# A separate slot schedule for the last step's output projection, layer norms and final residual

A Trainium2 kernel in raw Bass, reviewed for correctness before it was run.

## The reference

~~~python
import numpy as np
import jax
import jax.numpy as jnp
def _softmax(x, axis=-1):
    return jax.nn.softmax(x, axis=axis)
def _gelu(x):
    return jax.nn.gelu(x, approximate=True)
def _silu(x):
    return jax.nn.silu(x)
def _sigmoid(x):
    return jax.nn.sigmoid(x)
def _layernorm(x, axis=-1, eps=1e-05):
    m = jnp.mean(x, axis=axis, keepdims=True)
    v = jnp.var(x, axis=axis, keepdims=True)
    return (x - m) / jnp.sqrt(v + eps)
def _scatter_add(tgt, idx, src, axis=0):
    return tgt.at[idx].add(src)
def _segment_sum(src, seg, n):
    return jax.ops.segment_sum(src, seg, n)
kernel_name = 'mk_sandwich_d1_jaxref_r2_f86633'
def setup_inputs(seed: int=0):
    np.random.seed(seed)
    _w = jnp.asarray
    def _L0_attn_setup():
        import jax, jax.numpy as jnp
        import numpy as np
        DIM = 512
        HEADS = 16
        HEAD_DIM = DIM // HEADS
        WINDOW = 256
        NEG = -1000000000.0
        def _sliding_window_attn(x, Wq, bq, Wk, bk, Wv, bv, Wo, bo):
            B, S, D = x.shape
            H, hd, W = (HEADS, HEAD_DIM, WINDOW)
            nb = S // W
            def proj(Wp, bp):
                y = x @ Wp.T + bp
                return y.reshape(B, S, H, hd).transpose(0, 2, 1, 3)
            q = proj(Wq, bq)
            k = proj(Wk, bk)
            v = proj(Wv, bv)
            scale = hd ** (-0.5)
            qb = q.reshape(B, H, nb, W, hd)
            def window_kv(t):
                pad = jnp.concatenate([jnp.zeros((B, H, W, hd), t.dtype), t], axis=2)
                prev = pad[:, :, :S].reshape(B, H, nb, W, hd)
                cur = t.reshape(B, H, nb, W, hd)
                return jnp.concatenate([prev, cur], axis=3)
            kw = window_kv(k)
            vw = window_kv(v)
            scores = jnp.einsum('bhnqd,bhnkd->bhnqk', qb, kw) * scale
            t = jnp.arange(2 * W)
            s_ = jnp.arange(W)[:, None]
            n = jnp.arange(nb)[:, None, None]
            valid = (t <= s_ + W) & (t >= s_ + 1) & (n * W - W + t >= 0)
            scores = jnp.where(valid, scores, NEG)
            attn = jax.nn.softmax(scores, axis=-1)
            out = jnp.einsum('bhnqk,bhnkd->bhnqd', attn, vw)
            out = out.reshape(B, H, S, hd).transpose(0, 2, 1, 3).reshape(B, S, D)
            return out @ Wo.T + bo
        key = jax.random.key(seed)
        ks = jax.random.split(key, 9)
        s = 1.0 / np.sqrt(DIM)
        inp = {'x': jax.random.normal(ks[0], (2, 2048, DIM), dtype=jnp.float32)}
        for i, name in enumerate(['q', 'k', 'v', 'o']):
            inp[f'W{name}'] = jax.random.uniform(ks[1 + 2 * i], (DIM, DIM), jnp.float32, -s, s)
            inp[f'b{name}'] = jax.random.uniform(ks[2 + 2 * i], (DIM,), jnp.float32, -s, s)
        return inp
    _L0_attn_in = _L0_attn_setup()
    def _L0_ffn_setup():
        import jax, jax.numpy as jnp
        import numpy as np
        def _bitlinear(x, w_latent):
            scale = jax.lax.stop_gradient(jnp.clip(jnp.mean(jnp.abs(w_latent), axis=1, keepdims=True), 1e-05, None))
            tern = jnp.clip(jnp.round(w_latent / scale), -1.0, 1.0)
            w = w_latent + jax.lax.stop_gradient(tern - w_latent)
            return x @ (w * scale).T
        key = jax.random.key(seed)
        ks = jax.random.split(key, 6)
        dim, hidden, rank = (512, 2048, 16)
        B, S = (4, 2048)
        x = jax.random.normal(ks[0], (B, S, dim), dtype=jnp.float32)
        w_fc = 0.02 * jax.random.normal(ks[1], (hidden, dim), dtype=jnp.float32)
        w_proj = 0.02 * jax.random.normal(ks[2], (dim, hidden), dtype=jnp.float32)
        u = 0.02 * jax.random.normal(ks[3], (hidden, rank), dtype=jnp.float32)
        v = 0.02 * jax.random.normal(ks[4], (rank, dim), dtype=jnp.float32)
        fast_b = jax.random.normal(ks[5], (rank, rank), dtype=jnp.float32)
        gate = jnp.float32(0.05)
        return {'x': x, 'fast_b': fast_b, 'w_fc': w_fc, 'w_proj': w_proj, 'u': u, 'v': v, 'gate': gate}
    _L0_ffn_in = _L0_ffn_setup()
    _d = {'L0_attn_x': _L0_attn_in['x'], 'L0_attn_Wq': _L0_attn_in['Wq'], 'L0_attn_bq': _L0_attn_in['bq'], 'L0_attn_Wk': _L0_attn_in['Wk'], 'L0_attn_bk': _L0_attn_in['bk'], 'L0_attn_Wv': _L0_attn_in['Wv'], 'L0_attn_bv': _L0_attn_in['bv'], 'L0_attn_Wo': _L0_attn_in['Wo'], 'L0_attn_bo': _L0_attn_in['bo'], 'L0_ffn_fast_b': _L0_ffn_in['fast_b'], 'L0_ffn_w_fc': _L0_ffn_in['w_fc'], 'L0_ffn_w_proj': _L0_ffn_in['w_proj'], 'L0_ffn_u': _L0_ffn_in['u'], 'L0_ffn_v': _L0_ffn_in['v'], 'L0_ffn_gate': _L0_ffn_in['gate']}
    _x0 = _d['L0_attn_x']
    _d['L0_attn_x'] = jax.random.normal(jax.random.fold_in(jax.random.key(seed), 1), (8, 1024, 512), dtype=_x0.dtype)
    del _x0
    return _d
def reference(L0_attn_x, L0_attn_Wq, L0_attn_bq, L0_attn_Wk, L0_attn_bk, L0_attn_Wv, L0_attn_bv, L0_attn_Wo, L0_attn_bo, L0_ffn_fast_b, L0_ffn_w_fc, L0_ffn_w_proj, L0_ffn_u, L0_ffn_v, L0_ffn_gate):
    def _L0_attn_ref(x, Wq, bq, Wk, bk, Wv, bv, Wo, bo):
        import jax, jax.numpy as jnp
        import numpy as np
        DIM = 512
        HEADS = 16
        HEAD_DIM = DIM // HEADS
        WINDOW = 256
        NEG = -1000000000.0
        def _sliding_window_attn(x, Wq, bq, Wk, bk, Wv, bv, Wo, bo):
            B, S, D = x.shape
            H, hd, W = (HEADS, HEAD_DIM, WINDOW)
            nb = S // W
            def proj(Wp, bp):
                y = x @ Wp.T + bp
                return y.reshape(B, S, H, hd).transpose(0, 2, 1, 3)
            q = proj(Wq, bq)
            k = proj(Wk, bk)
            v = proj(Wv, bv)
            scale = hd ** (-0.5)
            qb = q.reshape(B, H, nb, W, hd)
            def window_kv(t):
                pad = jnp.concatenate([jnp.zeros((B, H, W, hd), t.dtype), t], axis=2)
                prev = pad[:, :, :S].reshape(B, H, nb, W, hd)
                cur = t.reshape(B, H, nb, W, hd)
                return jnp.concatenate([prev, cur], axis=3)
            kw = window_kv(k)
            vw = window_kv(v)
            scores = jnp.einsum('bhnqd,bhnkd->bhnqk', qb, kw) * scale
            t = jnp.arange(2 * W)
            s_ = jnp.arange(W)[:, None]
            n = jnp.arange(nb)[:, None, None]
            valid = (t <= s_ + W) & (t >= s_ + 1) & (n * W - W + t >= 0)
            scores = jnp.where(valid, scores, NEG)
            attn = jax.nn.softmax(scores, axis=-1)
            out = jnp.einsum('bhnqk,bhnkd->bhnqd', attn, vw)
            out = out.reshape(B, H, S, hd).transpose(0, 2, 1, 3).reshape(B, S, D)
            return out @ Wo.T + bo
        return _sliding_window_attn(x, Wq, bq, Wk, bk, Wv, bv, Wo, bo)
    def _L0_ffn_ref(x, fast_b, w_fc, w_proj, u, v, gate):
        import jax, jax.numpy as jnp
        import numpy as np
        def _bitlinear(x, w_latent):
            scale = jax.lax.stop_gradient(jnp.clip(jnp.mean(jnp.abs(w_latent), axis=1, keepdims=True), 1e-05, None))
            tern = jnp.clip(jnp.round(w_latent / scale), -1.0, 1.0)
            w = w_latent + jax.lax.stop_gradient(tern - w_latent)
            return x @ (w * scale).T
        h = _bitlinear(x, w_fc) + gate * (x @ v.T @ fast_b.T @ u.T)
        r = jnp.maximum(h, 0.0)
        return _bitlinear(r * r, w_proj)
    x = L0_attn_x
    x = x + _layernorm(_L0_attn_ref(_layernorm(x, axis=-1), L0_attn_Wq, L0_attn_bq, L0_attn_Wk, L0_attn_bk, L0_attn_Wv, L0_attn_bv, L0_attn_Wo, L0_attn_bo), axis=-1)
    x = x + _layernorm(_L0_ffn_ref(_layernorm(x, axis=-1), L0_ffn_fast_b, L0_ffn_w_fc, L0_ffn_w_proj, L0_ffn_u, L0_ffn_v, L0_ffn_gate), axis=-1)
    return x
_drawn_inputs = setup_inputs
def setup_inputs(seed=0):
    import zlib
    import numpy as np
    out = dict(_drawn_inputs(seed))
    spreads = {}
    factors = {'L0_attn_bq': 7.414,
     'L0_attn_bk': 8.0,
     'L0_ffn_fast_b': 3.788,
     'L0_ffn_u': 3.802,
     'L0_ffn_v': 3.367}
    for name, (base, spread) in spreads.items():
        noise = np.random.default_rng([zlib.crc32(name.encode()), seed]).standard_normal(out[name].shape)
        drawn = base * np.exp(spread * noise) if base else spread * noise
        out[name] = jnp.asarray(drawn.astype(out[name].dtype))
    for name, factor in factors.items():
        out[name] = (out[name] * factor).astype(out[name].dtype)
    return out
~~~

## The kernel before

This version passed the check below.

Parts that the change does not touch are left out, as marked.

~~~python
from contextlib import ExitStack
import concourse.bass as bass
from concourse import mybir
P = 128
BATCH, SEQ, D = 8, 1024, 512
HEADS, HD = 16, 32
HIDDEN, RANK = 2048, 16
WINDOW = 256
STEP = 256
TILES = STEP // P
PER_SEQ = SEQ // STEP
NSTEP = BATCH * PER_SEQ
KD = D // P
KH = HIDDEN // P
GROUP = P // HD
NGROUP = HEADS // GROUP
SLOTS = NGROUP * TILES * GROUP
NKC = WINDOW // P + 1
WIN = NKC * P
RING = 2 * STEP
ST = 3 * HD
HALF = GROUP * TILES // 2
KAPPA = 2.0 ** 15
QK_BITS = 11
LR = 6 * RANK
EXP_LN_SET = "natural_log_exp_and_others"
EPS = 1e-5
XS = 2.0 ** 11
NEG = -1e38
F32, F16, BF16, U32 = mybir.dt.float32, mybir.dt.float16, mybir.dt.bfloat16, mybir.dt.uint32
ALU, ACT, AX = mybir.AluOpType, mybir.ActivationFunctionType, mybir.AxisListType
NAT_SLOT, XT_SLOT = {22: 0}, {39: 0}
A_STATS, STAT_OUT, STAT_IN = {36: 0, 38: 1}, {41: 0}, {44: 0}
A_NORM, A_SPLIT = {46: 0, 48: 1}, {50: 0, 52: 1}
QK_SLOT = {25: (0, 0), 29: (0, 1), 31: (1, 0), 33: (1, 1), 39: (2, 0), 41: (2, 1), 47: (3, 0), 49: (3, 1)}
V_SLOT = {36: (0, 0), 37: (0, 1), 43: (1, 0), 45: (1, 1)}
STACK_SLOT = {21: 0, 29: 1, 37: 2, 44: 3}
XR_SLOT = {19: 0, 20: 1}
WO_SLOT = {18: (0, 0), 19: (0, 1), 21: (1, 0), 23: (1, 1)}
Y_NORM, B_STATS, B_NORM = {23: 0, 27: 1}, {26: 0, 30: 1}, {28: 0, 32: 1}
Z_SLOT = {40: 0}
FF1_SLOT = {44 + 2 * m: m for m in range(8)}
FF2_PIECES = 4
FF2_SLOT = {59: (0, 0), 60: (0, 1), 62: (0, 2), 64: (0, 3), 66: (1, 0), 67: (1, 1), 70: (1, 2), 74: (1, 3)}
PIECES = 8
QK_EARLY = ({25: (0, 0), 26: (0, 1), 27: (1, 0), 28: (1, 1), 29: (2, 0), 30: (2, 1), 62: (3, 0), 63: (3, 1)},
            {40: (0, 0), 41: (0, 1), 42: (1, 0), 43: (1, 1), 44: (2, 0), 45: (2, 1), 46: (3, 0), 47: (3, 1)})
V_EARLY = ({68: (0, 0), 69: (0, 1), 70: (1, 0), 71: (1, 1)}, {48: (0, 0), 49: (0, 1), 50: (1, 0), 51: (1, 1)})
FIRST_STACK = {35: 0, 37: 1, 39: 2, 73: 3}
SECOND_STATS, SECOND_ROWS, SECOND_TURN, SECOND_HI, SECOND_LO = {30: 1}, {31: 1}, {32: 1}, {33: 1}, {36: 1}
VALUE_MAX, VALUE_TURN, VALUE_SCALE, VALUE_HI, VALUE_LO, VALUE_CONSTS = {28: 2}, {31: 2}, {33: 2}, {39: 2}, {62: 2}, {66: 2}
WO_MAX, WO_TURN, WO_SCALE, WO_HI, WO_LO = {74: 3}, {79: 3}, {79: 3}, {82: 3}, {85: 3}
PIECE_SLOT = {60: 0, 64: 1, 71: 2, 75: 3, 81: 4, 86: 5, 91: 6, 100: 7}
PIECE_LOAD = {64: 2, 65: 3, 66: 4, 80: 5, 84: 6, 95: 7}
LATE_LOADS, KEY_REST = {38: 0}, {30: 1}
CONST_SLOT = {86: 0, 89: 1, 91: 2, 92: 3, 93: 4, 94: 5, 113: 6, 115: 7}
BEGIN, DRAIN = -2, 3
LAG_EXP, LAG_PARTS, LAG_SHIFT, LAG_PLACE = 1, 2, 4, 5
LAG_T, LAG_TEXP, LAG_MASK, LAG_PV, LAG_OT_HI, LAG_OT_LO = 12, 13, 14, 16, 17, 18
def need(eng, sem, value):
    if isinstance(value, int) and value <= 0:
        return
    eng.wait_ge(sem, value)
# ... lines 64 to 66 left out
    eng.wait_ge(consts, 1)
    eng.wait_ge(sem, value)
class Iteration:
    def __init__(self, t, p):
        self.t, self.p = t, p
    def has(self, k):
        return not isinstance(self.t, int) or 0 <= self.t + k < NSTEP
    def step(self, k):
        return self.t + k, (self.p + k) % PER_SEQ
def run_iterations(eng, body):
    for t in range(BEGIN, NSTEP + DRAIN):
        body(Iteration(t, t % PER_SEQ))
def due(it, table, slot, lag, base, early=None, late=0):
    for back in range(3):
        if it.has(base - back):
            t, p = it.step(base - back)
            at = slot - lag + back * SLOTS
            entry = early[t].get(at - late) if early and t < 2 else table.get(at)
            if entry is not None:
                yield t, p, entry
def prologue(it, table, slot, lag):
    entry = table.get((it.t - BEGIN) * SLOTS + slot - lag)
    if entry is not None:
        yield entry
def lagged(it, slot, lag):
    j = slot - lag
    back = 0 if j >= 0 else 1
    return (it.has(-back), *it.step(-back), j + back * SLOTS)
def block_of(j):
    return j // (TILES * GROUP), j // GROUP % TILES, j % GROUP
def tile_of(p, i):
    hg, half, r = i // (2 * GROUP), i // GROUP % 2, i % GROUP
    if p:
        return hg, half, r, i
    return (hg, half, r, hg * GROUP + r) if half else None
def tiles_before(t, p):
    return t * 28 - (0, 12, 8, 4)[p]
def tiles_through(t, p, hg):
    if isinstance(t, int) and t < 0:
        return 0
    return tiles_before(t, p) + tile_of(p, 2 * GROUP * hg + 2 * GROUP - 1)[3] + 1
def group_of(tile):
    seq, n = divmod(tile, 112)
    p, n = (0, 2 * n) if n < 16 else (1 + (n - 16) // 32, (n - 16) % 32)
    return (seq * PER_SEQ + p) * NGROUP + n // (2 * GROUP)
def key_chunks(p, qc):
    c = p * TILES + qc
    return [(i, c - NKC + 1 + i) for i in range(NKC) if c - NKC + 1 + i >= 0]
def steps(nc, A, W, out):
    with ExitStack() as ctx:
        def sb(name, shape, dt):
            return ctx.enter_context(nc.sbuf_tensor(name, shape, dt))
        def bank(name):
            return ctx.enter_context(nc.psum_tensor(name, [P, 512], F32))
        def sem(name):
            return ctx.enter_context(nc.semaphore(name))
# ... lines 123 to 131 left out
        V = sb("V", [P, SEQ // P, D], F32)
        NSM, NPT = 3, 12
# ... lines 134 to 142 left out
        PT = sb("PT", [P, NPT, 3, P], F32)
        OT = sb("OT", [P, 2, NGROUP, STEP], F16)
        yb = sb("yb", [P, TILES, D], F32)
        x1 = sb("x1", [P, 2, TILES, D], F32)
        x2T = sb("x2T", [P, 2, KD, STEP], F16)
        z_h, z_m, z6 = (sb(n, [LR, STEP], BF16) for n in ("z_h", "z_m", "z6"))
        z_r = sb("z_r", [LR, STEP], F32)
        r32, sq32 = sb("r32", [P, 2, 2 * STEP], F32), sb("sq32", [P, 2, 2 * STEP], F32)
        r2 = sb("r2", [P, 2, KH, STEP], F16)
        yc = yb
        lnst = sb("lnst", [P, 4, 6], F32)
        lnmv = sb("lnmv", [P, 4, 2], F32)
        lnve = sb("lnve", [P, 4, 1], F32)
        lnrs = sb("lnrs", [P, 4, 2], F32)
        rows_hop = nc.dram_tensor("rows_hop", (2, STEP, 2), F32, kind="Internal").ap()
        x2_hop = nc.dram_tensor("x2_hop", (2, TILES, P, D), F32, kind="Internal").ap()
        qk_hop = nc.dram_tensor("qk_hop", (NGROUP, P, 4 * STEP), F16, kind="Internal").ap()
# ... lines 160 to 215 left out
        M = {n: sem(n) for n in names}
# ... lines 217 to 225 left out
        NA = 6
        NC = 3
        NF = 5
# ... lines 229 to 255 left out
        def _(sp):
# ... lines 257 to 280 left out
            def x2_in(t, i):
                sp.wait_ge(M[f"x2_out{i}"], (t + 1) * GROUP * 16)
                need(sp, M["r2_lo"], t * (KH // 2) - 1 + i if t else 0)
                sp.dma_start(r32[:, i], x2_hop[t % 2, i]).then_inc(M[f"x2_in{i}"], 16)
            def weights():
# ... lines 286 to 325 left out
                                     pieces[:, :, j]).then_inc(M[f"stacked{hg}"], 16)
            def body(it):
                for s in range(SLOTS):
                    ok, t, p, j = lagged(it, s, LAG_SHIFT)
                    if ok and j % 8 == 7:
                        place_shift(t, p, j // 8)
                    for t, p, _ in due(it, STAT_IN, s, 0, 3):
                        if t > 1:
                            rows_in(t)
                    for t, p, _ in due(it, STAT_OUT, s, 0, 3):
                        if t > 1:
                            rows_out(t)
                    for t, p, i in due(it, B_NORM, s, 4, -1):
                        x2_in(t, i)
                    for t, p, i in due(it, B_NORM, s, 2, -1):
                        x2_out(t, i)
                    for t, p, _ in due(it, XT_SLOT, s, 0, 3):
                        if t > 1:
                            load_turned(t)
                    for t, p, _ in due(it, NAT_SLOT, s, 0, 3):
                        if t > 2:
                            load_natural(t)
                    for hg in prologue(it, FIRST_STACK, s, 0):
                        stack(0, 0, hg)
                    for _ in prologue(it, LATE_LOADS, s, 0):
                        late_loads()
                    for t, p, (hg, w) in due(it, QK_SLOT, s, 4, 2, QK_EARLY, 3):
# ... lines 353 to 357 left out
                    for t, p, (i, piece) in due(it, FF2_SLOT, s, 6, -1):
                        if piece == FF2_PIECES - 1:
                            sp.wait_ge(M["c_out"], t * TILES + i + 1)
                            sp.dma_start(xrow(out, t, i), yc[:, i, :]).then_inc(M[f"stored{i}"], 16)
                    for t, p, i in due(it, XR_SLOT, s, 0, -1):
                        if t == 0:
                            sp.wait_ge(M["u_block"], 2)
                        need(sp, M["c_out"], (t - 2) * TILES + i + 1)
                        sp.dma_start(x1[:, p % 2, i, :], xrow(A["x"], t, i)).then_inc(M[f"xr_in{i}"], 16)
            weights()
            run_iterations(sp, body)
            for i in range(TILES):
                sp.wait_ge(M[f"stored{i}"], 16 * NSTEP)
        @block.tensor
        def _(pe):
# ... lines 373 to 405 left out
            def turn_factors(h):
                pe.wait_ge(M["u_ready"], 1)
                if h == 0:
                    pe.wait_ge(M["pool_ready"], 4)
                    pe.wait_ge(M["max_read"], 5)
                else:
                    pe.wait_ge(M["u_back"], 1)
                for j in range(8):
# ... lines 414 to 460 left out
            def weighted_values(t, p, hg):
                last = tile_of(p, 8 * hg + 2 * GROUP - 1)[3]
                pe.wait_ge(M["T_masked"], tiles_before(t, p) + last + 1)
                need(pe, M["OT_lo"], t * NGROUP + hg)
                if t == 0 and hg == 0:
# ... lines 466 to 535 left out
            def hidden(t, m):
                b = m % 2
                if t == 0 and m == 0:
                    pe.wait_ge(M["f_back"], 4 * PIECES)
                    pe.wait_ge(M["u_back"], 2)
                    pe.wait_ge(M["s2_done"], 1)
                need(pe, M[f"F_free{b}"], t * NF + m // 2)
                for half in range(2):
                    mc = 2 * m + half
                    for k in range(KD):
                        for part in range(2):
                            pe.matmul(Fb[b][:, half * STEP:(half + 1) * STEP],
                                      W["t1"][:, mc, k, :], x2T[:, part, k, :],
                                      start=(half == 0 and k == 0 and part == 0), stop=False,
                                      skip_group_check=True)
            def hidden_low_rank(t, m):
# ... lines 552 to 559 left out
            def ff_out(t, i, q):
# ... lines 561 to 567 left out
                for m in range(q * KH // FF2_PIECES, (q + 1) * KH // FF2_PIECES):
                    for part in range(2):
                        mm = pe.matmul(o[:, :], r2[:, part, m, i * P:(i + 1) * P], W["t2"][:, m, :],
                                       start=(m == 0 and part == 0), stop=(m == KH - 1 and part == 1),
                                       skip_group_check=True)
                if q == FF2_PIECES - 1:
                    mm.then_inc(M[f"F_full{i}"], 1)
            def body(it):
                for s in range(SLOTS):
# ... lines 577 to 595 left out
                    ok, t, p, i = lagged(it, s, LAG_PV)
                    if ok and i % 8 == 7:
                        weighted_values(t, p, i // 8)
                    for t, p, m in due(it, FF1_SLOT, s, 1, -1):
                        hidden_low_rank(t, m)
                    for t, p, (i, half) in due(it, V_SLOT, s, 0, 2, V_EARLY):
                        values(t, i, half)
                    for t, p, (hg, w) in due(it, QK_SLOT, s, 0, 2, QK_EARLY):
                        queries_keys(t, hg, w)
                    for k in prologue(it, VALUE_TURN, s, 0):
                        turn_columns(k, [red[:, 4:5]])
                    for t in prologue(it, SECOND_TURN, s, 0):
                        for i in range(TILES):
                            turn_x(t, i)
                    for t, p, (i, half) in due(it, WO_SLOT, s, 0, -1):
                        out_projection(t, i, half)
                    for t, p, _ in due(it, Z_SLOT, s, 0, -1):
                        low_rank(t)
                    for t, p, m in due(it, FF1_SLOT, s, 0, -1):
                        hidden(t, m)
                    for t, p, (i, piece) in due(it, FF2_SLOT, s, 0, -1):
                        ff_out(t, i, piece)
                    ok, t, p, i = lagged(it, s, LAG_T)
                    if ok and tile_of(p, i):
                        scores_transposed(t, p, i)
            weights()
            run_iterations(pe, body)
        @block.scalar
        def _(act):
# ... lines 625 to 647 left out
            def load_piece(n):
                if n > 4:
                    act.wait_ge(M["f_mask"], 4 * (5 if n == 7 else n - 3) + 4)
                src = (A["w_fc"].rearrange("(m p) i -> p m i", p=P)[:, 4 * n:4 * n + 4, :] if n < 4 else
                       A["w_proj"].rearrange("(c p) (m i) -> p c m i", p=P, m=4)[:, n - 4])
                act.dma_start(f_raw[n].rearrange("p (m i) -> p m i", m=4), src).then_inc(M[f"f_in{n}"], 16)
            def take_piece(n, q):
                g = 4 * n + q
                act.wait_ge(M["f_block"], g + 1)
                if n < 4:
                    dst, src = W["t1"][:, g].rearrange("p k n -> p (k n)"), Fb[g % 2][:, :]
                else:
                    dst, src = W["t2"][:, 4 * q:4 * q + 4, (n - 4) * P:(n - 3) * P], Fb[g % 2][:, :].rearrange("p (m n) -> p m n", m=4)
                act.activation(dst, src, ACT.Copy).then_inc(M["f_back"], 1)
# ... lines 662 to 665 left out
            def piece_sums(n, q):
                if n > 3 and q > 0:
                    return
                act.wait_ge(M[f"f_in{n}"], 16)
# ... lines 670 to 708 left out
            def a_hi(t, i):
                if t < 2:
                    act.wait_ge(M["x_block"], t * TILES + i + 1)
                else:
                    act.wait_ge(M["a_xn"], (t - 2) * TILES + i + 1)
                    act.wait_ge(M["A_full"], t * NA if t > 2 else NA)
                cols = slice(i * P, (i + 1) * P)
                act.activation(turned_of(t)[:, 0, :, cols], split_source(t, i), ACT.Copy).then_inc(M["a_xh"], 1)
# ... lines 717 to 750 left out
            def body(it):
                for s in range(SLOTS):
                    ok, t, p, i = lagged(it, s, LAG_TEXP)
                    if ok and tile_of(p, i):
                        exponentials_transposed(t, p, i)
                    ok, t, p, j = lagged(it, s, LAG_EXP)
# ... lines 757 to 771 left out
                    for q in range(4):
                        for n in prologue(it, PIECE_SLOT, s, 8 + q):
                            take_piece(n, q)
                    for h in range(2):
                        for k in prologue(it, CONST_SLOT, s, 5 + 2 * h):
                            if k == 5:
                                take_factors(h)
                    for w in prologue(it, WO_HI, s, 0):
                        weight_hi(w)
                    for q in range(4):
                        for n in prologue(it, PIECE_SLOT, s, q):
                            piece_sums(n, q)
                    for t, p, i in due(it, B_NORM, s, 6, -1):
                        b_hi(t, i)
                    for t, p, (hg, w) in due(it, QK_SLOT, s, 1, 2, QK_EARLY, 1):
                        if w == 1:
                            qk_bias(t, hg)
                    for t in prologue(it, SECOND_HI, s, 0):
                        for i in range(TILES):
                            a_hi(t, i)
                    ok, t, p, i = lagged(it, s, LAG_OT_HI)
                    if ok and i % 8 == 7:
                        out_hi(t, p, i // 8)
                    for t, p, _ in due(it, Z_SLOT, s, 1, -1):
                        z_first(t)
# ... lines 797 to 801 left out
        def _(v):
            count = {}
            def then(ins, sem="dve_step"):
                count[sem] = count.get(sem, 0) + 1
                ins.then_inc(M[sem], 1)
                v.wait_ge(M[sem], count[sem])
            def leading_power(c0, c1):
                then(v.tensor_scalar(p2[:, c0:c1].bitcast(U32), bnd[:, c0:c1].bitcast(U32), 0x7F800000, None,
                                     ALU.bitwise_and))
            def inverse_powers(c0, c1, least=1e-20):
                then(v.tensor_scalar(bnd[:, c0:c1], bnd[:, c0:c1], least, None, ALU.max))
                leading_power(c0, c1)
                then(v.reciprocal(inv[:, c0:c1], p2[:, c0:c1]))
# ... lines 815 to 824 left out
            def weight_lo(w, c0=0, c1=KD):
                n = 2 * (c0 > 0) + w if w < 2 else 2 + w
                v.wait_ge(M["w_hi"], n + 1)
                v.scalar_tensor_tensor(w_part(w, 1, c0, c1), w_source(w, c0, c1), sW[:, w:w + 1], w_part(w, 0, c0, c1),
                                       ALU.mult, ALU.subtract).then_inc(M["w_lo"], 1)
            def query_key_consts():
                c = W["c"]
                then(v.scalar_tensor_tensor(bnd[:, 4:6], redA[:, 0:2], 1.01 * D, redA[:, 2:4], ALU.mult, ALU.add))
                inverse_powers(4, 6, 1.0)
                v.scalar_tensor_tensor(c[:, 0:2], inv[:, 4:6], 2.0 ** QK_BITS / XS, p2[:, 0:2], ALU.mult, ALU.mult)
# ... lines 835 to 843 left out
            def value_consts():
                c = W["c"]
                v.wait_ge(M["bv_in"], 16)
                then(v.tensor_reduce(redA[:, 5:6], W["bv"][:], AX.X, ALU.max, apply_absolute_value=True))
                then(v.scalar_tensor_tensor(bnd[:, 6:7], redA[:, 4:5], 1.01 * D, redA[:, 5:6], ALU.mult, ALU.add))
                inverse_powers(6, 7)
                v.scalar_tensor_tensor(c[:, 2:3], inv[:, 6:7], 2.0 ** 14 / XS, p2[:, 2:3], ALU.mult, ALU.mult)
# ... lines 851 to 906 left out
            def ffn_consts(k):
                c = W["c"]
                if k == 0:
# ... lines 910 to 912 left out
                    then(v.tensor_tensor(vsq, vp[:, :, 0:RANK], vp[:, :, 0:RANK], ALU.mult))
                    v.tensor_reduce(vss[:, 0:1], vsq, AX.XY, ALU.add).then_inc(M["col_max"], 1)
                if k == 1:
                    read_columns(4, redA[:, 8:9], 0, 1, ALU.max)
                    read_columns(4, vss[:, 1:2], 1, 2, ALU.add).then_inc(M["max_read"], 1)
                    v.wait_ge(M["max_read"], 5)
                    v.tensor_tensor(pow_in[:, 0:1], redA[:, 7:8], vss[:, 1:2], ALU.mult)
# ... lines 920 to 990 left out
            def v_evacuate(t, p, i):
# ... lines 992 to 995 left out
                v.scalar_tensor_tensor(V[:, p * TILES + i, :], a_bank(t, v_pos(t, i))[:, :], W["c"][:, 2:3], W["bv"][:],
                                       ALU.mult, ALU.add).then_inc(M["V_free"], 1)
            def qk_hi(t, hg):
                v.wait_ge(M["Q_free"], t * NGROUP + hg + 1)
                if hg > 1:
                    v.wait_ge(M[f"qk_out{hg - 2}"], (t + 1) * 16)
                else:
                    need(v, M[f"qk_out{hg + 2}"], t * 16)
                v.tensor_copy(qkp[:, hg % 2, :, 0], qk32[:, hg % 2]).then_inc(M["qk_hi_done"], 1)
            def y_evacuate(t, i):
                v.wait_ge(M["C_full"], t * NC + i + 1)
                need(v, M[f"stored{i}"], (t - 1) * 16)
                v.scalar_tensor_tensor(yb[:, i], Cb[:, :], W["c"][:, 4:5], W["bo"][:], ALU.mult,
                                       ALU.add).then_inc(M["C_free"], 1)
            def y_stats(t, i):
                n = t * TILES + i
                v.wait_ge(M["C_free"], t * TILES + i + 1)
                ln_stats("y", 1, yb[:, i], n)
                v.tensor_scalar(lnve[:, 1, :], lnmv[:, 1, 1:2], EPS, None, ALU.add).then_inc(M["y_ve"], 1)
            def y_norm(t, i):
                n = t * TILES + i
# ... lines 1017 to 1019 left out
            def b_stats(t, p, i):
                n = t * TILES + i
                v.wait_ge(M["x1_done"], n + 1)
                ln_stats("b", 2, x1[:, p % 2, i, :], n)
                v.tensor_scalar(lnve[:, 2, :], lnmv[:, 2, 1:2], EPS, XS ** -2, ALU.add,
                                ALU.mult).then_inc(M["b_ve"], 1)
            def b_norm(t, p, i):
                n = t * TILES + i
                v.wait_ge(M["b_rs"], n + 1)
                v.tensor_scalar(yb[:, i], x1[:, p % 2, i, :], lnmv[:, 2, 0:1], lnrs[:, 2, 0:1], ALU.subtract,
                                ALU.mult).then_inc(M["b_xn"], 1)
            def b_turn(t, i):
                n = t * TILES + i
                v.wait_ge(M["b_xn"], n + 1)
                need(v, M["r2_lo"], t * (KH // 2) - 1 + i if t else 0)
                v.transpose(sq32[:, i].rearrange("p (b k j) -> p k b j", b=GROUP, k=KD),
                            yb[:, i].rearrange("p (k b j) -> p k b j", k=KD, b=GROUP)).then_inc(M["b_turned"], 1)
# ... lines 1037 to 1039 left out
            def z_rest(t):
                v.wait_ge(M["z_hi"], t + 1)
                need(v, M["z_done"], t)
                v.scalar_tensor_tensor(z_r[:], z_h[:], W["zsel"][0:LR, 0:1], Cb[0:LR, 0:STEP], ALU.mult,
                                       ALU.add).then_inc(M["z_r1"], 1)
            def z_last(t):
                v.wait_ge(M["z_mid"], t + 1)
                need(v, M["F_full1"], t * NF - 1)
                v.scalar_tensor_tensor(z6[:], z_m[:], W["zsel"][0:LR, 1:2], z_r[:], ALU.mult,
                                       ALU.add).then_inc(M["z_done"], 1)
            def square_lo(t, m):
                hi, lo = (r2[:, k, 2 * m:2 * m + 2, :].rearrange("p m n -> p (m n)") for k in range(2))
# ... lines 1052 to 1054 left out
            def c_evacuate(t, i):
                v.wait_ge(M[f"F_full{i}"], (t + 1) * NF)
                need(v, M[f"stored{i}"], t * 16)
                v.tensor_tensor(yc[:, i, :], Fb[i][:, :], W["s2"][:], ALU.mult).then_inc(M[f"F_free{i}"], 1)
            def c_stats(t, i):
                n = t * TILES + i
                v.wait_ge(M[f"F_free{i}"], (t + 1) * NF)
                ln_stats("c", 3, yc[:, i, :], n)
                v.tensor_scalar(lnve[:, 3, :], lnmv[:, 3, 1:2], EPS, None, ALU.add).then_inc(M["c_ve"], 1)
            def c_norm(t, i):
                n = t * TILES + i
                v.wait_ge(M["c_rs"], n + 1)
                v.tensor_scalar(yc[:, i, :], yc[:, i, :], lnmv[:, 3, 0:1], lnrs[:, 3, 0:1], ALU.subtract,
                                ALU.mult).then_inc(M["c_n"], 1)
            def body(it):
                for s in range(SLOTS):
                    ok, t, p, j = lagged(it, s, LAG_SHIFT - 1)
                    if ok and j % 8 == 7:
                        turn_shift(t, j // 8)
                    for t, p, (i, half) in due(it, V_SLOT, s, 1, 2, V_EARLY, 1):
                        if half == 1:
                            v_evacuate(t, p, i)
                    for t, p, i in due(it, A_SPLIT, s, 1, 3):
                        if t > 1:
                            a_lo(t, i)
                    for t, p, i in due(it, B_NORM, s, 7, -1):
                        b_lo(t, i)
                    for t, p, (i, half) in due(it, WO_SLOT, s, 1, -1):
                        if half == 1:
                            y_evacuate(t, i)
                    for t, p, (i, piece) in due(it, FF2_SLOT, s, 1, -1):
                        if piece == FF2_PIECES - 1:
                            c_evacuate(t, i)
                    ok, t, p, i = lagged(it, s, LAG_OT_LO)
                    if ok and i % 8 == 7:
                        out_lo(t, i // 8)
                    for t, p, (hg, w) in due(it, QK_SLOT, s, 2, 2, QK_EARLY, 2):
                        if w == 1:
                            qk_hi(t, hg)
                    if it.has(0):
                        masked_scores(it.t, it.p, s)
                    for t, p, _ in due(it, Z_SLOT, s, 2, -1):
                        z_rest(t)
                    for t, p, _ in due(it, Z_SLOT, s, 4, -1):
                        z_last(t)
                    for t, p, m in due(it, FF1_SLOT, s, 4, -1):
                        square_lo(t, m)
                    for t, p, (i, half) in due(it, WO_SLOT, s, 2, -1):
                        if half == 1:
                            y_stats(t, i)
                    for t, p, (i, piece) in due(it, FF2_SLOT, s, 2, -1):
                        if piece == FF2_PIECES - 1:
                            c_stats(t, i)
                    for t, p, i in due(it, A_STATS, s, 0, 3):
                        if t > 1:
                            a_stats(t, i)
                    for t, p, i in due(it, Y_NORM, s, 0, -1):
                        y_norm(t, i)
                    for t, p, i in due(it, B_NORM, s, 0, -1):
                        b_norm(t, p, i)
                    for t, p, i in due(it, B_NORM, s, 1, -1):
                        b_turn(t, i)
                    for t, p, i in due(it, B_STATS, s, 0, -1):
                        b_stats(t, p, i)
                    for t, p, (i, piece) in due(it, FF2_SLOT, s, 4, -1):
                        if piece == FF2_PIECES - 1:
                            c_norm(t, i)
                    for w in prologue(it, KEY_REST, s, 0):
                        weight_lo(w, 1, KD)
                    for t in prologue(it, SECOND_STATS, s, 0):
                        for i in range(TILES):
                            a_stats(t, i)
                        v.tensor_scalar(idn, idf, -1.0, None, ALU.mult).then_inc(M["neg_ready"], 1)
                    for w in prologue(it, VALUE_MAX, s, 0):
                        value_max()
# ... lines 1130 to 1157 left out
        def _(g):
# ... lines 1159 to 1176 left out
            def weights():
# ... lines 1178 to 1184 left out
                g.wait_ge(M["pool_ready"], 1)
                g.affine_select(out=idf, in_=idf, compare_op=ALU.not_equal, fill=1.0, base=0,
                                pattern=[[-1, P]], channel_multiplier=1).then_inc(M["pool_ready"], 1)
                g.wait_ge(M["pool_ready"], 2)
                g.tensor_copy(idh, idf).then_inc(M["pool_ready"], 1)
                g.tensor_copy(idb, idf).then_inc(M["pool_ready"], 1)
                for part in range(2):
                    last = g.affine_select(out=W["ksel"][:], in_=W["ksel"][:], compare_op=ALU.not_equal, fill=KAPPA,
                                           base=-ST - part * GROUP, pattern=[[-1, GROUP]], channel_multiplier=1)
                    last.then_inc(M["key_rows"], 1)
                    g.wait_ge(M["key_rows"], part + 1)
                g.memset(QK3[ST:P, :, 0, :], 0.0).then_inc(M["key_rows"], 1)
                g.wait_ge(M["key_rows"], 3)
                a_rstd(0)
                m0, m2 = W["mask"][:, 0:P], W["mask"][:, WIN - P:WIN]
                g.affine_select(out=m0, in_=m0, compare_op=ALU.is_gt, fill=NEG, base=0,
                                pattern=[[1, P]], channel_multiplier=-1)
                g.affine_select(out=m2, in_=m2, compare_op=ALU.is_ge, fill=NEG, base=0,
                                pattern=[[-1, P]], channel_multiplier=1)
                for col, group in ((0, 3), (1, 5)):
                    zs = W["zsel"][:, col:col + 1]
                    last = g.affine_select(out=zs, in_=zs, compare_op=ALU.is_ge, fill=0.0, base=-group * RANK,
                                           pattern=[[0, 1]], channel_multiplier=1)
                last.then_inc(M["pool_ready"], 1)
                g.wait_ge(M["qk_consts"], 1)
            def low_rank_factors(k):
# ... lines 1211 to 1219 left out
                if k == 5:
# ... lines 1221 to 1224 left out
                    for n, part in enumerate((0, 1, 2, 0, 1, 0)):
                        last = g.tensor_copy(u_stack[:, :, n * RANK:(n + 1) * RANK], u_part[:, part])
                    last.then_inc(M["u_ready"], 1)
            def shift_parts(t, hg):
                n = t * NGROUP + hg
# ... lines 1230 to 1245 left out
            def mask_tile(t, p, i):
# ... lines 1247 to 1249 left out
                if half == 0:
                    g.affine_select(out=blk, in_=blk, compare_op=ALU.is_gt, fill=zero, base=0,
                                    pattern=[[0, 2], [-1, P]], channel_multiplier=1).then_inc(M["T_masked"], 1)
                else:
                    g.affine_select(out=blk, in_=blk, compare_op=ALU.is_ge, fill=zero, base=0,
                                    pattern=[[0, 2], [1, P]], channel_multiplier=-1).then_inc(M["T_masked"], 1)
            def qk_lo(t, hg):
                g.wait_ge(M["qk_hi_done"], t * NGROUP + hg + 1)
                g.tensor_tensor(qkp[:, hg % 2, :, 1], qk32[:, hg % 2], qkp[:, hg % 2, :, 0],
                                ALU.subtract).then_inc(M["qk_lo_done"], 1)
            def first_residual(t, p, i):
                n = t * TILES + i
                g.wait_ge(M["y_n"], n + 1)
                g.wait_ge(M[f"xr_in{i}"], (t + 1) * 16)
                g.tensor_tensor(x1[:, p % 2, i, :], yb[:, i], x1[:, p % 2, i, :], ALU.add).then_inc(M["x1_done"], 1)
            def square(t, m):
                g.wait_ge(M[f"F_free{m % 2}"], t * NF + m // 2 + 1)
                need(g, M["r2_lo"], t * (KH // 2) + m - 1)
                g.tensor_tensor(sq32[:, m % 2], r32[:, m % 2], r32[:, m % 2], ALU.mult).then_inc(M["r2_sq"], 1)
            def second_residual(t, p, i):
                n = t * TILES + i
                g.wait_ge(M["c_n"], n + 1)
                g.tensor_tensor(yc[:, i, :], yc[:, i, :], x1[:, p % 2, i, :], ALU.add).then_inc(M["c_out"], 1)
            def body(it):
                for s in range(SLOTS):
                    ok, t, p, j = lagged(it, s, LAG_PARTS)
                    if ok and j % 8 == 7:
                        shift_parts(t, j // 8)
                    ok, t, p, i = lagged(it, s, LAG_MASK)
                    if ok and tile_of(p, i):
                        mask_tile(t, p, i)
                    for t, p, i in due(it, A_STATS, s, 2, 3):
                        if t > 1 and i == TILES - 1:
                            a_rstd(t)
                    for t, p, i in due(it, A_NORM, s, 0, 3):
                        if t > 1:
                            a_norm(t, i)
                    for k in prologue(it, CONST_SLOT, s, 1):
                        if k in (4, 5):
                            low_rank_factors(k)
                        if k == 1:
                            g.wait_ge(M["pow_in_done"], 1)
                            g.tensor_tensor(pow_out, pow_in, pow_ex, ALU.pow).then_inc(M["pow_done"], 1)
                    for t, p, (i, half) in due(it, WO_SLOT, s, 3, -1):
                        if half == 1:
                            rstd("y", 1, t * TILES + i)
                    for t, p, i in due(it, B_STATS, s, 1, -1):
                        rstd("b", 2, t * TILES + i)
                    for t, p, (i, piece) in due(it, FF2_SLOT, s, 3, -1):
                        if piece == FF2_PIECES - 1:
                            rstd("c", 3, t * TILES + i)
                    for t, p, m in due(it, FF1_SLOT, s, 3, -1):
                        square(t, m)
                    for t, p, (hg, w) in due(it, QK_SLOT, s, 3, 2, QK_EARLY, 2):
                        if w == 1:
                            qk_lo(t, hg)
                    for t in prologue(it, SECOND_STATS, s, 1):
                        a_rstd(t)
                    for t, p, i in due(it, Y_NORM, s, 1, -1):
                        first_residual(t, p, i)
                    for t, p, (i, piece) in due(it, FF2_SLOT, s, 5, -1):
                        if piece == FF2_PIECES - 1:
                            second_residual(t, p, i)
            weights()
            run_iterations(g, body)
def build(nc, A, out):
    with ExitStack() as ctx:
        def sb(name, shape, dt):
            return ctx.enter_context(nc.sbuf_tensor(name, shape, dt))
        W = {
            "w": sb("w_attn", [P, 4, KD, 2, KD, P], F16),
# ... lines 1321 to 1332 left out
            "consts": ctx.enter_context(nc.semaphore("consts_ready")),
        }
        steps(nc, A, W, out)
def kernel(**inputs):
# ... lines 1337 to 1341 left out
    for name, a in inputs.items():
# ... lines 1343 to 1350 left out
        if short == "x":
            a = a.reshape(BATCH * SEQ, D)
            xt = np.ascontiguousarray(a.reshape(NSTEP, STEP, KD, P).transpose(0, 3, 2, 1)).reshape(NSTEP, P, KD * STEP)
            arrays["in_xt"] = xt
            A["xt"] = nc.dram_tensor("in_xt", xt.shape, mybir.dt.from_np(xt.dtype), kind="ExternalInput").ap()
# ... lines 1356 to 1358 left out
        A[short] = nc.dram_tensor(f"in_{short}", a.shape, mybir.dt.from_np(a.dtype), kind="ExternalInput").ap()
    out = nc.dram_tensor("out_0", (BATCH * SEQ, D), F32, kind="ExternalOutput").ap()
# ... lines 1361 to 1364 left out
~~~

## The change

The last step has no later attention work to hide behind, so its tail can be packed more tightly. `due` gains a `last` table that is used only for `t == NSTEP - 1`, and `LAST_WO_SLOT`, `LAST_Y_NORM`, `LAST_B_STATS` and `LAST_B_NORM` move the output projection and both layer norms forward by a few slots on every engine. The very last residual add also moves from the pool engine to the vector engine, directly after `c_norm`, which saves one engine hand-off before the final store.

~~~diff
--- before.py
+++ after.py
@@ -38,8 +38,10 @@
 XR_SLOT = {19: 0, 20: 1}
 WO_SLOT = {18: (0, 0), 19: (0, 1), 21: (1, 0), 23: (1, 1)}
 Y_NORM, B_STATS, B_NORM = {23: 0, 27: 1}, {26: 0, 30: 1}, {28: 0, 32: 1}
 Z_SLOT = {40: 0}
+LAST_WO_SLOT = {17: (0, 0), 18: (0, 1), 19: (1, 0), 20: (1, 1)}
+LAST_Y_NORM, LAST_B_STATS, LAST_B_NORM = {23: 0, 25: 1}, {26: 0, 28: 1}, {28: 0, 30: 1}
 FF1_SLOT = {44 + 2 * m: m for m in range(8)}
 FF2_PIECES = 4
 FF2_SLOT = {59: (0, 0), 60: (0, 1), 62: (0, 2), 64: (0, 3), 66: (1, 0), 67: (1, 1), 70: (1, 2), 74: (1, 3)}
 PIECES = 8
@@ -75,14 +77,17 @@
         return self.t + k, (self.p + k) % PER_SEQ
 def run_iterations(eng, body):
     for t in range(BEGIN, NSTEP + DRAIN):
         body(Iteration(t, t % PER_SEQ))
-def due(it, table, slot, lag, base, early=None, late=0):
+def due(it, table, slot, lag, base, early=None, late=0, last=None):
     for back in range(3):
         if it.has(base - back):
             t, p = it.step(base - back)
             at = slot - lag + back * SLOTS
-            entry = early[t].get(at - late) if early and t < 2 else table.get(at)
+            if last and t == NSTEP - 1:
+                entry = last.get(at)
+            else:
+                entry = early[t].get(at - late) if early and t < 2 else table.get(at)
             if entry is not None:
                 yield t, p, entry
 def prologue(it, table, slot, lag):
     entry = table.get((it.t - BEGIN) * SLOTS + slot - lag)
@@ -334,11 +339,11 @@
                             rows_in(t)
                     for t, p, _ in due(it, STAT_OUT, s, 0, 3):
                         if t > 1:
                             rows_out(t)
-                    for t, p, i in due(it, B_NORM, s, 4, -1):
+                    for t, p, i in due(it, B_NORM, s, 4, -1, last=LAST_B_NORM):
                         x2_in(t, i)
-                    for t, p, i in due(it, B_NORM, s, 2, -1):
+                    for t, p, i in due(it, B_NORM, s, 2, -1, last=LAST_B_NORM):
                         x2_out(t, i)
                     for t, p, _ in due(it, XT_SLOT, s, 0, 3):
                         if t > 1:
                             load_turned(t)
@@ -606,9 +611,9 @@
                         turn_columns(k, [red[:, 4:5]])
                     for t in prologue(it, SECOND_TURN, s, 0):
                         for i in range(TILES):
                             turn_x(t, i)
-                    for t, p, (i, half) in due(it, WO_SLOT, s, 0, -1):
+                    for t, p, (i, half) in due(it, WO_SLOT, s, 0, -1, last=LAST_WO_SLOT):
                         out_projection(t, i, half)
                     for t, p, _ in due(it, Z_SLOT, s, 0, -1):
                         low_rank(t)
                     for t, p, m in due(it, FF1_SLOT, s, 0, -1):
@@ -780,9 +785,9 @@
                         weight_hi(w)
                     for q in range(4):
                         for n in prologue(it, PIECE_SLOT, s, q):
                             piece_sums(n, q)
-                    for t, p, i in due(it, B_NORM, s, 6, -1):
+                    for t, p, i in due(it, B_NORM, s, 6, -1, last=LAST_B_NORM):
                         b_hi(t, i)
                     for t, p, (hg, w) in due(it, QK_SLOT, s, 1, 2, QK_EARLY, 1):
                         if w == 1:
                             qk_bias(t, hg)
@@ -1065,8 +1070,11 @@
                 n = t * TILES + i
                 v.wait_ge(M["c_rs"], n + 1)
                 v.tensor_scalar(yc[:, i, :], yc[:, i, :], lnmv[:, 3, 0:1], lnrs[:, 3, 0:1], ALU.subtract,
                                 ALU.mult).then_inc(M["c_n"], 1)
+                if n == NSTEP * TILES - 1:
+                    v.wait_ge(M["c_n"], n + 1)
+                    v.tensor_tensor(yc[:, i, :], yc[:, i, :], x1[:, (NSTEP - 1) % 2, i, :], ALU.add).then_inc(M["c_out"], 1)
             def body(it):
                 for s in range(SLOTS):
                     ok, t, p, j = lagged(it, s, LAG_SHIFT - 1)
                     if ok and j % 8 == 7:
@@ -1076,11 +1084,11 @@
                             v_evacuate(t, p, i)
                     for t, p, i in due(it, A_SPLIT, s, 1, 3):
                         if t > 1:
                             a_lo(t, i)
-                    for t, p, i in due(it, B_NORM, s, 7, -1):
+                    for t, p, i in due(it, B_NORM, s, 7, -1, last=LAST_B_NORM):
                         b_lo(t, i)
-                    for t, p, (i, half) in due(it, WO_SLOT, s, 1, -1):
+                    for t, p, (i, half) in due(it, WO_SLOT, s, 1, -1, last=LAST_WO_SLOT):
                         if half == 1:
                             y_evacuate(t, i)
                     for t, p, (i, piece) in due(it, FF2_SLOT, s, 1, -1):
                         if piece == FF2_PIECES - 1:
@@ -1098,24 +1106,24 @@
                     for t, p, _ in due(it, Z_SLOT, s, 4, -1):
                         z_last(t)
                     for t, p, m in due(it, FF1_SLOT, s, 4, -1):
                         square_lo(t, m)
-                    for t, p, (i, half) in due(it, WO_SLOT, s, 2, -1):
+                    for t, p, (i, half) in due(it, WO_SLOT, s, 2, -1, last=LAST_WO_SLOT):
                         if half == 1:
                             y_stats(t, i)
                     for t, p, (i, piece) in due(it, FF2_SLOT, s, 2, -1):
                         if piece == FF2_PIECES - 1:
                             c_stats(t, i)
                     for t, p, i in due(it, A_STATS, s, 0, 3):
                         if t > 1:
                             a_stats(t, i)
-                    for t, p, i in due(it, Y_NORM, s, 0, -1):
+                    for t, p, i in due(it, Y_NORM, s, 0, -1, last=LAST_Y_NORM):
                         y_norm(t, i)
-                    for t, p, i in due(it, B_NORM, s, 0, -1):
+                    for t, p, i in due(it, B_NORM, s, 0, -1, last=LAST_B_NORM):
                         b_norm(t, p, i)
-                    for t, p, i in due(it, B_NORM, s, 1, -1):
+                    for t, p, i in due(it, B_NORM, s, 1, -1, last=LAST_B_NORM):
                         b_turn(t, i)
-                    for t, p, i in due(it, B_STATS, s, 0, -1):
+                    for t, p, i in due(it, B_STATS, s, 0, -1, last=LAST_B_STATS):
                         b_stats(t, p, i)
                     for t, p, (i, piece) in due(it, FF2_SLOT, s, 4, -1):
                         if piece == FF2_PIECES - 1:
                             c_norm(t, i)
@@ -1267,8 +1275,10 @@
                 need(g, M["r2_lo"], t * (KH // 2) + m - 1)
                 g.tensor_tensor(sq32[:, m % 2], r32[:, m % 2], r32[:, m % 2], ALU.mult).then_inc(M["r2_sq"], 1)
             def second_residual(t, p, i):
                 n = t * TILES + i
+                if n == NSTEP * TILES - 1:
+                    return
                 g.wait_ge(M["c_n"], n + 1)
                 g.tensor_tensor(yc[:, i, :], yc[:, i, :], x1[:, p % 2, i, :], ALU.add).then_inc(M["c_out"], 1)
             def body(it):
                 for s in range(SLOTS):
@@ -1289,12 +1299,12 @@
                             low_rank_factors(k)
                         if k == 1:
                             g.wait_ge(M["pow_in_done"], 1)
                             g.tensor_tensor(pow_out, pow_in, pow_ex, ALU.pow).then_inc(M["pow_done"], 1)
-                    for t, p, (i, half) in due(it, WO_SLOT, s, 3, -1):
+                    for t, p, (i, half) in due(it, WO_SLOT, s, 3, -1, last=LAST_WO_SLOT):
                         if half == 1:
                             rstd("y", 1, t * TILES + i)
-                    for t, p, i in due(it, B_STATS, s, 1, -1):
+                    for t, p, i in due(it, B_STATS, s, 1, -1, last=LAST_B_STATS):
                         rstd("b", 2, t * TILES + i)
                     for t, p, (i, piece) in due(it, FF2_SLOT, s, 3, -1):
                         if piece == FF2_PIECES - 1:
                             rstd("c", 3, t * TILES + i)
@@ -1304,9 +1314,9 @@
                         if w == 1:
                             qk_lo(t, hg)
                     for t in prologue(it, SECOND_STATS, s, 1):
                         a_rstd(t)
-                    for t, p, i in due(it, Y_NORM, s, 1, -1):
+                    for t, p, i in due(it, Y_NORM, s, 1, -1, last=LAST_Y_NORM):
                         first_residual(t, p, i)
                     for t, p, (i, piece) in due(it, FF2_SLOT, s, 5, -1):
                         if piece == FF2_PIECES - 1:
                             second_residual(t, p, i)
~~~

## The check

The check is the build for the chip, then a run in the instruction-level simulator with its race detector on. The run must end, and the outputs must be finite and agree with the reference within bounds. The ways it can end:

A. it passes
B. a data race: two accesses to the same memory (SBUF, PSUM or DRAM) that nothing orders, a PSUM bank conflict among them
C. a semaphore race: a wait that different increments can meet, or an increment or clear that is not ordered with a wait and can change what the wait sees
D. deadlock or hang: instructions wait on each other for ever, whether the build finds the cycle, the simulator stops, or the run times out
E. NaN or inf turns up in an output or on the way
F. wrong values: finite, but they differ from the reference by more than the check allows
G. a read of memory that was never written or still holds another tile's data, or an access out of bounds
H. the build refuses the kernel: no space, an operand or instruction that the hardware rules do not allow, or a check of the builder such as low-precision accumulation
I. the chip stops the program with an error

## The review, before the run

All changed work is for t = 31. The slots below are in iteration 32, where base -1 selects t = 31.

**Output projection: safe.** `out_lo` for group 3 runs on the vector engine at slot 17 (lag 18, i = 31), and PE's first projection is now also at 17. PE only waits there, because `out_lo` needs nothing later from PE. `y_evacuate` moves to 19 and 21. Tile 1's projection at 19 needs the evacuation of tile 0, which needs only PE's slot 18. `stored1` of t = 29 is issued at SP slot 16, before vector slot 21.

**b norm: safe.** `b_stats(1)` and `b_norm(0)` share slot 28, and the body lists `b_norm` first. `b_turn(1)` at 31 needs `r2_lo` 248, which `square_lo(30, 7)` supplies at 30. `x2_in`, `x2_out`, `b_hi` and `b_lo` move together.

**Final residual: safe.** `(NSTEP - 1) % 2` is 1, and so is p % 2 for p = 3. The same-engine wait on `c_n` orders the read of `yc`. `b_stats` has already waited for `x1_done` 64. `c_out` now has two incrementers, but the vector increment follows `c_rs` 64. Pool raises that after its own `second_residual(31, 0)`, so the wait for 63 cannot be met by the wrong increment. The total stays 64.

**y norm: least trust.** Its statistics have one slot for both tiles: `lnmv[:, 1]`, `lnve[:, 1]` and `lnrs[:, 1]`. The old order on the vector engine was:
- `y_stats(0)` at 21
- `y_norm(0)` at 23
- `y_stats(1)` at 25
- `y_norm(1)` at 27

Each norm finished with the slot before the next stats began. `LAST_WO_SLOT` puts (0, 1) at 18 and (1, 1) at 20, and `y_stats` has lag 2. The new order is:
- `y_stats(0)` at 20
- `y_stats(1)` at 22
- `y_norm(0)` at 23
- `y_norm(1)` at 25

So tile 1's statistics are written before tile 0 is normalized. There are two consequences.

1. `y_norm(0)` finds tile 1's mean in `lnmv[:, 1]`.

2. `y_stats(1)` raises `y_ve` to 64 at slot 22. That releases `rstd("y", 1, 63)` on pool (slot 23), which overwrites `lnrs[:, 1]`. `y_norm(0)` on the vector engine has yet to read `lnrs[:, 1]` for n = 62, and its wait on `y_rs` 63 is met by the earlier `rstd`. In the old order, `y_norm(0)` preceded the `y_ve` increment that released the second `rstd`, and that was a visible ordering. Now a pool write and a vector read of the same bytes have nothing between them.

An accidental order through the FF work was looked for. Pool's `square(30, 4)` follows the second `rstd` in slot 23, but the vector engine's `square_lo(30, 4)` comes at 24, after `y_norm(0)`. Pool's `square(30, 3)` at 21 depends only on `F_free1` 152 and `r2_lo` 242, both well before `y_norm(0)`. Neither direction is covered.

The older hazard on `lnve[:, 1]`, the first `rstd`'s read against `y_stats(1)`'s write, is probably covered by luck. `square_lo(30, 3)` precedes `y_stats(1)` in vector slot 22, and it should depend on pool's `square(30, 3)`, which follows the first `rstd` in pool slot 21.

**What remains open.** `ln_stats`, `rstd` and the body of `y_norm` are not shown.
- If `ln_stats` waits for the previous `y_n`, the vector engine waits for its own later instruction and hangs.
- If only `rstd` has such a wait, `lnrs` is ordered and the wrong mean remains. The rows of the two tiles have similar statistics, so that error would be modest.
- The old order needed neither guard, and the norm semaphores are named unevenly (`y_n`, `b_xn`, `c_n`), so a generic guard is less likely.

The Trainium skill's Big Picture page says engines run in parallel and are ordered only by semaphores, which is what is missing here.

Chances: A 4%, B 69%, C 2%, D 13%, E 1%, F 9%, G 1%, H 1%, I 0%.

Forecast: B.

## The result

The version failed with a data race.

~~~text
RaceCondition: Single-core race (core 0)
WRITE(lnrs) without proper synchronization with prior op READ(lnrs) which is DVE instruction #4570, but this WRITE is only synchronized with DVE instructions through #4569.
Prior Instruction I-44436 : DVE TensorScalarPtr wait:S[y_rs]>=63 out=[dt.float32@yb_set:[[1024, 128], [1, 512]]] in=[dt.float32@yb_set:[[1024, 128], [1, 512]], dt.float32@lnmv_set+2:[[8, 128], [1, 1]], dt.float32@lnrs_set+2:[[8, 128], [1, 1]]] op0=AluOpType.subtract reverse0=False op1=AluOpType.mult reverse1=False apply_transpose=False is_tensor_scalar_addr=False is_scalar_tensor_tensor=False is_tensor_tensor_scan=False negate_second_output=False  update:S[y_n]++1
Current Instruction I-50865 :  PL TensorTensor wait:S[y_ve]>=64 out=[dt.float32@lnrs_set+2:[[8, 128], [1, 1]]] in=[dt.float32@lnve_set+1:[[4, 128], [1, 1]], dt.float32@nhalf_set:[[1, 128], [1, 1]]] op=AluOpType.pow  update:S[y_rs]++1
~~~

## The repair

A later version passed the same check. Against the failing version:

~~~diff
--- before.py
+++ after.py
@@ -33,20 +33,20 @@
 A_STATS, STAT_OUT, STAT_IN = {36: 0, 38: 1}, {41: 0}, {44: 0}
 A_NORM, A_SPLIT = {46: 0, 48: 1}, {50: 0, 52: 1}
 QK_SLOT = {25: (0, 0), 29: (0, 1), 31: (1, 0), 33: (1, 1), 39: (2, 0), 41: (2, 1), 47: (3, 0), 49: (3, 1)}
 V_SLOT = {36: (0, 0), 37: (0, 1), 43: (1, 0), 45: (1, 1)}
 STACK_SLOT = {21: 0, 29: 1, 37: 2, 44: 3}
 XR_SLOT = {19: 0, 20: 1}
 WO_SLOT = {18: (0, 0), 19: (0, 1), 21: (1, 0), 23: (1, 1)}
 Y_NORM, B_STATS, B_NORM = {23: 0, 27: 1}, {26: 0, 30: 1}, {28: 0, 32: 1}
 Z_SLOT = {40: 0}
-LAST_WO_SLOT = {17: (0, 0), 18: (0, 1), 19: (1, 0), 20: (1, 1)}
-LAST_Y_NORM, LAST_B_STATS, LAST_B_NORM = {23: 0, 25: 1}, {26: 0, 28: 1}, {28: 0, 30: 1}
+LAST_WO_SLOT = {17: (0, 0), 18: (0, 1), 20: (1, 0), 21: (1, 1)}
+LAST_Y_NORM, LAST_B_STATS, LAST_B_NORM = {22: 0, 25: 1}, {25: 0, 28: 1}, {27: 0, 30: 1}
 FF1_SLOT = {44 + 2 * m: m for m in range(8)}
 FF2_PIECES = 4
 FF2_SLOT = {59: (0, 0), 60: (0, 1), 62: (0, 2), 64: (0, 3), 66: (1, 0), 67: (1, 1), 70: (1, 2), 74: (1, 3)}
 PIECES = 8
 QK_EARLY = ({25: (0, 0), 26: (0, 1), 27: (1, 0), 28: (1, 1), 29: (2, 0), 30: (2, 1), 62: (3, 0), 63: (3, 1)},
             {40: (0, 0), 41: (0, 1), 42: (1, 0), 43: (1, 1), 44: (2, 0), 45: (2, 1), 46: (3, 0), 47: (3, 1)})
 V_EARLY = ({68: (0, 0), 69: (0, 1), 70: (1, 0), 71: (1, 1)}, {48: (0, 0), 49: (0, 1), 50: (1, 0), 51: (1, 1)})
 FIRST_STACK = {35: 0, 37: 1, 39: 2, 73: 3}
 SECOND_STATS, SECOND_ROWS, SECOND_TURN, SECOND_HI, SECOND_LO = {30: 1}, {31: 1}, {32: 1}, {33: 1}, {36: 1}
~~~

## Why

The y norm keeps its statistics for both tiles in one place. `y_stats` calls `ln_stats("y", 1, ...)` and writes `lnve[:, 1, :]`. The pool engine's `rstd("y", 1, ...)` writes the `lnrs` entry, and `y_norm` reads it. The entry may be reused for tile 1 only after `y_norm` for tile 0 has read it.

In the failing version no line shown waits for that before the second `rstd`: pool's wait for `y_n` in `first_residual(0)` comes at slot 24, after it. In the old order it held: the vector engine issued `y_norm(0)` before `y_stats(1)`. The increment of `y_ve` that releases the second `rstd` therefore came after the read.

`LAST_WO_SLOT = {17: (0, 0), 18: (0, 1), 19: (1, 0), 20: (1, 1)}` breaks this for t = 31. `y_stats` has lag 2 after half 1, and `rstd` has lag 3. The order becomes:
- `y_stats(0)` on the vector engine at slot 20, and its `rstd` on pool at 21;
- `y_stats(1)` on the vector engine at 22, raising `y_ve` to 64;
- `rstd` for tile 1 on pool at 23;
- `y_norm(0)` on the vector engine at 23, from `LAST_Y_NORM = {23: 0, 25: 1}`.

The message names this pair. The read waits for `y_rs` 63, which is n + 1 for n = 31 × 2 + 0. It reads `lnrs_set+2`, which is the entry with index 1. The write is the pool power instruction waiting for `y_ve` 64, so n = 63. It is synchronized only through instruction #4569, and the read is #4570. That fits `y_norm(0)` coming directly after the last instruction of `y_stats(1)`.

The message also settles two points that the left-out lines had hidden. `y_stats(1)` did not hang on a wait for `y_n`, and the second `rstd` had no ordering against `y_norm(0)`.

In this run the read came first, so `lnrs` had not yet been overwritten. A second fault lies in the vector engine's own order: `y_norm(0)` takes its mean from `lnmv[:, 1]` after `y_stats(1)` has refilled it. The run stopped at the race, so no values were compared.

The repair moves `(1, 1)` to 21, so `y_stats(1)` runs at 23, and moves `y_norm(0)` to 22. The read of `lnrs` now precedes the `y_ve` increment on the vector engine, and pool waits for that increment. The mean is read before it is refilled. `y_norm(0)` has also waited for `y_rs` 63 before `lnve` is rewritten. This is a cure and not a silencing.

Both moves are needed as placed. The body runs the `y_stats` loop before the `Y_NORM` loop within a slot. With only `(1, 1)` moved, both would share slot 23. With only `y_norm(0)` moved, both would share slot 22. Either way `y_stats(1)` would still come first (not run).

Moving `(1, 0)` from 19 to 20 does not bear on the fault, because `y_evacuate`, `y_stats` and `rstd` act only on half 1. The tile 0 entries of `LAST_B_STATS` and `LAST_B_NORM` move one slot earlier to follow the earlier norm. In the failing version the b statistics were not refilled early, since `b_norm(0)` comes before `b_stats(1)` in slot 28. The `last` argument and the moved final residual add are untouched by the repair, and that version passes.

The run got past the rewrite of `lnve` by `y_stats(1)` with no report, which agrees with the order that the review thought probable, though the lines shown do not prove it. How large the error from the wrong mean would be is not known.

## On a chip

It could do harm on a chip as well: the Trainium skill's Big Picture page says the engines run in parallel, are ordered only by semaphores, and that unsynchronized access to the same memory is a real hazard, so pool could overwrite `lnrs` before `y_norm(0)` reads it. Apart from that race, the vector engine's program order gives tile 0 the mean of tile 1, which rests on the code shown, with the body of `ln_stats` left out. Neither was run on a chip.

## The review in hindsight

The review was right, in letter and in cause. The deciding step was to add the lags to both tables and write the old and new vector orders side by side, which showed `y_stats(1)` at 22 ahead of `y_norm(0)` at 23. It then followed the released instruction across engines: "`y_norm(0)` on the vector engine has yet to read `lnrs[:, 1]` for n = 62". Those are the two instructions in the message, with `y_ve` 64 and `y_rs` 63.

It also looked for an accidental order through `square` and `square_lo` before calling the pair unordered. It separated the wrong mean, which follows from the vector engine's own order, from the race on `lnrs`. The waits it had to leave open because lines were left out are settled by the message: neither the hang nor the hidden ordering was there.

## What to carry to other kernels

When a schedule table is retimed, list for every single-copy buffer the order of fill, use and refill after the lags are added, including the order of the loops inside one slot. If the only thing protecting a buffer was that its reader stood before the semaphore increment that releases the next writer, moving either one past the other removes the protection without touching any wait. Check this per buffer and per engine: here `lnrs` was a race between two engines, while `lnmv` was refilled too early on a single one.
